# A change to a kernel

A Trainium2 kernel in raw Bass. Each change is traced through the code before it is run; then its result is given, and at the end why.

## The inputs

From the reference program:

~~~python
kernel_name = 'mk_gnn_resnorm_d1_gnn_r8_c74cbb'
_drawn_inputs = setup_inputs
def setup_inputs(seed: int=0):
    np.random.seed(seed)
    _w = jnp.asarray
    def _rec_inputs():
        import jax
        import jax.numpy as jnp
        _gk = jax.random.key(seed)
        x = -0.0003713 + 1 * jax.random.normal(jax.random.fold_in(_gk, 1), (6250, 256), jnp.float32)
        src = jax.random.randint(jax.random.fold_in(_gk, 2), (100000,), 0, 6250, jnp.int32)
        dst = jnp.minimum((6250 * jax.random.uniform(jax.random.fold_in(_gk, 3), (100000,)) ** 2.0).astype(jnp.int32), 49999)
        _o = jnp.argsort(dst, stable=True)
        src = src[_o]
        dst = dst[_o]
        edge_attr_64 = 0.000189758 + 1.00013 * jax.random.normal(jax.random.fold_in(_gk, 12), (100000, 64), jnp.float32)
        return (x, src, dst, edge_attr_64)
    x, src, dst, edge_attr_64 = _rec_inputs()
    def _L0_gnn_setup():
        import jax, jax.numpy as jnp
        import numpy as np
        N_NODES = 6250
        N_EDGES = 100000
        NODE_IN = 256
        EDGE_OUT = 64
        GLOBAL_IN = 128
        NODE_OUT = 256
        HIDDEN = 512
        N_GRAPHS = 64
        key = jax.random.key(seed)
        ks = jax.random.split(key, 8)
        x = jax.random.normal(ks[0], (N_NODES, NODE_IN), dtype=jnp.float32)
        edge_index = jax.random.randint(ks[1], (2, N_EDGES), 0, N_NODES, dtype=jnp.int64)
        edge_attr = jax.random.normal(ks[2], (N_EDGES, EDGE_OUT), dtype=jnp.float32)
        u = jax.random.normal(ks[3], (N_GRAPHS, GLOBAL_IN), dtype=jnp.float32)
        batch = jnp.sort(jax.random.randint(ks[4], (N_NODES,), 0, N_GRAPHS, dtype=jnp.int64))
        in_dim = NODE_IN + EDGE_OUT + GLOBAL_IN
        b1s = 1.0 / np.sqrt(in_dim)
        b2s = 1.0 / np.sqrt(HIDDEN)
        W1 = jax.random.uniform(ks[5], (in_dim, HIDDEN), dtype=jnp.float32, minval=-b1s, maxval=b1s)
        b1 = jnp.zeros((HIDDEN,), dtype=jnp.float32)
        W2 = jax.random.uniform(ks[6], (HIDDEN, NODE_OUT), dtype=jnp.float32, minval=-b2s, maxval=b2s)
        b2 = jnp.zeros((NODE_OUT,), dtype=jnp.float32)
        return {'x': x, 'edge_index': edge_index, 'edge_attr': edge_attr, 'u': u, 'batch': batch, 'W1': W1, 'b1': b1, 'W2': W2, 'b2': b2}
    _L0_gnn_all = _L0_gnn_setup()
    _L0_gnn_in = {k: v for k, v in _L0_gnn_all.items() if k in ('u', 'W1', 'b1', 'W2', 'b2')}
    del _L0_gnn_all
    return {'x': x, 'src': src, 'dst': dst, 'edge_attr_64': edge_attr_64, 'L0_gnn_u': _L0_gnn_in['u'], 'L0_gnn_W1': _L0_gnn_in['W1'], 'L0_gnn_b1': _L0_gnn_in['b1'], 'L0_gnn_W2': _L0_gnn_in['W2'], 'L0_gnn_b2': _L0_gnn_in['b2']}
def setup_inputs(seed=0):
    import zlib
    import numpy as np
    out = dict(_drawn_inputs(seed))
    spreads = {'L0_gnn_b1': (0.0, 0.1), 'L0_gnn_b2': (0.0, 0.1)}
    factors = {}
    for name, (base, spread) in spreads.items():
        noise = np.random.default_rng([zlib.crc32(name.encode()), seed]).standard_normal(out[name].shape)
        drawn = base * np.exp(spread * noise) if base else spread * noise
        out[name] = jnp.asarray(drawn.astype(out[name].dtype))
    for name, factor in factors.items():
        out[name] = (out[name] * factor).astype(out[name].dtype)
    return out
~~~

## The kernel

This version passes the check below. Parts that the changes do not touch are left out, as marked.

~~~python
from contextlib import ExitStack
import concourse.bass as bass
from concourse import mybir
F32 = mybir.dt.float32
F32R = mybir.dt.float32r
BF16 = mybir.dt.bfloat16
I16 = mybir.dt.int16
I32 = mybir.dt.int32
U32 = mybir.dt.uint32
ALU = mybir.AluOpType
ACT = mybir.ActivationFunctionType
AX = mybir.AxisListType
P = 128
NODES, DIM = 6250, 256
EDGES, FEAT = 100000, 64
HID = 512
EPS = 1e-5
NP = 125
COLS = NODES // NP
BUCKETS = COLS // 2
ROW = FEAT + 1
XPART = 112
KX = DIM // P
KH = HID // P
FULL = EDGES // P
PART_ROWS = EDGES - FULL * P
BT = 4
CB = 4
CT = BT * CB
CHUNKS = -(-(FULL + 1) // CT)
TILES = CHUNKS * CT
BATCHES = CHUNKS * CB
HALF_T = CT // 2
GROUP = 5
SLOTS = GROUP
assert (BT * P + BUCKETS * (GROUP - 1)) // GROUP <= P
MOST_GROUPS = (BT * P + BUCKETS * (GROUP - 1)) // GROUP
PART = 3 * FEAT + 4
AUX = FEAT + 4
ONE, NODE = 3 * FEAT, 3 * FEAT + 2
GROW = SLOTS * PART
SUPERS = (BATCHES * MOST_GROUPS + BUCKETS * (P - 1)) // P
ZERO_SUPER = SUPERS
TRASH = (SUPERS + 1) * P
TRASH_SLOTS = CB
ZTRASH = TRASH + TRASH_SLOTS * P
SORT_ROWS = ZTRASH + BUCKETS * P
E1 = BUCKETS + 1
PAD = 16
SOON = 24
MAGIC = 12582912.0
FAR = 1.0e6
BIN = BUCKETS * CT
BANK_COLS = 512 // ROW
PAIR_BANKS = -(-BUCKETS // BANK_COLS)
BANKS = 2 * PAIR_BANKS
SUP_BUFS = 4
SUP_TURNS = SUPERS // SUP_BUFS
DVE_SLOTS = 3
POOL_SLOT = 3
ACT_SLOT = 4
TURN = 3
TURNS = CHUNKS // TURN
assert CHUNKS == TURNS * TURN + 1
X_PIECES = 8
X_PIECE = COLS * DIM // X_PIECES
B2_FROM, B2_TO = 12, 37
assert (B2_TO - B2_FROM) * 2 == COLS
STEPS = COLS // 2
PAIR = 10
PAIRS = STEPS // PAIR
NW = 2 * NP
def build(nc, x, src, attr, u, w1, b1, w2, b2, out):
    sorted_rows = nc.dram_tensor("sorted_rows", [SORT_ROWS, GROW], BF16, kind="Internal").ap()
    first_d = nc.dram_tensor("first_d", [BATCHES, E1], BF16, kind="Internal").ap()
    jump_d = nc.dram_tensor("jump_d", [BATCHES, E1], F32, kind="Internal").ap()
    where_d = nc.dram_tensor("where_d", [2, 2 * P], I32, kind="Internal").ap()
    src_main = src[0:FULL * P].rearrange("(p t) -> p t", p=P)
    attr_main = attr[0:FULL * P, :].rearrange("(p t) f -> p (t f)", p=P)
    x_v = x.rearrange("(p c) d -> p (c d)", p=NP)
# ... lines 81 to 83 left out
    with ctx:
        def sb(name, shape, dt=F32):
            return ctx.enter_context(nc.sbuf_tensor(name, shape, dt))
        def edge_sb(name, shape, dt=F32):
            return edge_ctx.enter_context(nc.sbuf_tensor(name, shape, dt))
        def pb(name, shape, dt=F32):
            return ctx.enter_context(nc.psum_tensor(name, shape, dt))
        def sem(name):
            return ctx.enter_context(nc.semaphore(name))
        ident = sb("ident", [P, P])
        b2_all = sb("b2_all", [P, DIM])
        eps_col = sb("eps_col", [P, 1])
        where_row = sb("where_row", [1, 2 * 2 * P], I32)
        node_of = sb("node_of", [P, 2 * P], I16)
        pre = sb("pre", [P, COLS * HID // P * NP])
        stats = sb("stats", [P, 2, 2, 6])
        mv = sb("mv", [P, 2, 2, 2])
        std = sb("std", [P, 2, 2])
        rstd = sb("rstd", [P, 2, 2])
        shift = sb("shift", [P, 2, 2])
        rcount = sb("rcount", [P, COLS])
        zeros = sb("zeros", [P, P], BF16)
        w1x = edge_sb("w1x", [P, KX, HID])
        xt = edge_sb("xt", [P, KX, NP])
        u_col = edge_sb("u_col", [P, 1])
        b1_col = edge_sb("b1_col", [P, KH])
        hid_bias = edge_sb("hid_bias", [P, KH])
        x_stage = [edge_sb(f"x_stage{a}", [P, DIM]) for a in range(TURN)]
        tri = edge_sb("tri", [P, P], BF16)
        tri_strict = edge_sb("tri_strict", [P, P], BF16)
        ones = edge_sb("ones", [P, P], BF16)
        group_size = edge_sb("group_size", [P, P], BF16)
        place_of = edge_sb("place_of", [P, SLOTS * P], I16)
        pos = edge_sb("pos", [P, TILES])
        picked = edge_sb("picked", [P, BATCHES])
# ... lines 119 to 125 left out
        aux = [edge_sb(f"aux{a}", [P, CT, AUX], BF16) for a in range(TURN)]
        perm = [edge_sb(f"perm{s}", [P, BT, SLOTS * P], BF16) for s in range(CB)]
        payload = [edge_sb(f"payload{s}", [P, GROW], BF16) for s in range(CB)]
        lane_i = edge_sb("lane_i", [P, 1], I32)
# ... lines 130 to 155 left out
        H_AT = (COLS * KH * NP * 4 - CHUNKS * BIN * 2) // 4
        in_bucket = pre[:, H_AT:COLS * KH * NP].bitcast(BF16)
        def early(at, n):
            return pre[:, at:at + n]
# ... lines 160 to 168 left out
        jumps = early(jumps_at, BATCHES * E1)
        assert jumps_at + BATCHES * E1 <= H_AT
        xs = sb("xs", [P, COLS * DIM])
        means = sb("means", [P, COLS * FEAT])
        z_both = sb("z", [P, 2 * 2 * DIM])
        z = [z_both[:, b * 2 * DIM:(b + 1) * 2 * DIM] for b in range(2)]
        w2_raw = z_both[:, :]
        w2r = [sb(f"w2_{part}", [P, KH * DIM], F32R) for part in ("high", "low")]
        w1er = [sb(f"w1e_{part}", [FEAT, HID], F32R) for part in ("high", "low")]
        aggt = [[sb(f"aggt{b}_{part}", [FEAT, NW], F32R) for part in ("high", "low")] for b in range(2)]
        w1e_raw = means[0:FEAT, 0:HID]
        h_ctx = ExitStack()
        sup = [h_ctx.enter_context(nc.sbuf_tensor(f"sup{k}", [P, SLOTS, PART], BF16)) for k in range(SUP_BUFS)]
        onehot = [h_ctx.enter_context(nc.sbuf_tensor(f"onehot{k}", [P, SLOTS, 2 * P], BF16)) for k in range(SUP_BUFS)]
        apart = [h_ctx.enter_context(nc.sbuf_tensor(f"apart{k}", [P, 2 * P], BF16)) for k in range(2)]
        h_ctx.close()
        h_r = [[sb(f"h{b}_{part}", [P, KH * NW], F32R) for part in ("high", "low")] for b in range(2)]
        place_in = [sup[k][:, :, NODE:NODE + 2].bitcast(F32) for k in range(SUP_BUFS)]
        ps = pb("ps", [P, 8 * 512])
        def bank(k, n=512, at=0):
            return ps[:, k * 512 + at:k * 512 + at + n]
        count_p = bank(0, BIN)
        before_p = bank(1, CB * BUCKETS).rearrange("p (s b) -> p s b", s=CB)
        total_p = bank(2, BUCKETS)
        slot_p = [[bank(3 * a + r // 2, PART, r % 2 * 256) for r in range(SLOTS)] for a in range(2)]
        slots_p = [ps[:, 3 * a * 512:3 * a * 512 + SLOTS * 256].rearrange("p (r w) -> p r w", w=256)[:, :, 0:PART]
                   for a in range(2)]
        xt_p = bank(6, KX * NP)
        rank_p = bank(6, BIN)
        bias_p = bank(7, KH)
# ... lines 199 to 203 left out
        s_fill = sem("s_fill")
        s_const = sem("s_const")
        s_clear = sem("s_clear")
        s_src = sem("s_src")
# ... lines 208 to 233 left out
        s_pos = sem("s_pos")
        s_perm = sem("s_perm")
        s_sorted = sem("s_sorted")
        s_pay = sem("s_pay")
        s_sent = [sem(f"s_sent{s}") for s in range(CB)]
        s_x = [sem(f"s_x{a}") for a in range(TURN)]
        s_xt_p = sem("s_xt_p")
        s_xt = sem("s_xt")
        s_pre_p = sem("s_pre_p")
        s_pre = sem("s_pre")
        s_sup = [sem(f"s_sup{k}") for k in range(SUP_BUFS)]
        s_hot_d = sem("s_hot_d")
        s_hot_p = sem("s_hot_p")
        s_hot_a = sem("s_hot_a")
        s_apart = sem("s_apart")
        s_added = sem("s_added")
        s_table = sem("s_table")
        s_xs = sem("s_xs")
        s_xb = sem("s_xb")
        s_own_act = sem("s_own_act")
        s_own_dve = sem("s_own_dve")
        s_own_pool = sem("s_own_pool")
        s_w2 = sem("s_w2")
        s_rc = sem("s_rc")
        s_agg = sem("s_agg")
        s_aggt_p = sem("s_aggt_p")
        s_aggt = sem("s_aggt")
        s_aggt_lo = sem("s_aggt_lo")
        s_h_p = sem("s_h_p")
        s_hsum = sem("s_hsum")
        s_h = sem("s_h")
        s_relu = sem("s_relu")
        s_h_lo = sem("s_h_lo")
        s_w_hi = sem("s_w_hi")
# ... lines 268 to 277 left out
        PSUM_FREE = 2
        PERM_FREE = CB
        SUP_FREE = SUP_BUFS
        block = ctx.enter_context(nc.Block())
        @block.sync
        def _(sp):
# ... lines 284 to 288 left out
            def load_attr(a, c):
                sp.dma_start(attr_buf[a][:, 0, :, :].rearrange("p t f -> p (t f)"),
                             attr_main[:, bass.ds(c * (CT * FEAT), CT * FEAT)]).then_inc(s_attr[a], 16)
            def load_x(a, c):
                for lo, hi in ((0, XPART), (XPART, NP)):
                    sp.dma_start(x_stage[a][lo:hi, :], x_v[lo:hi, bass.ds(c * DIM, DIM)]).then_inc(s_x[a], 16)
            for a in range(TURN):
                load_attr(a, a)
            sp.dma_start(w1u, w1[DIM + FEAT:DIM + FEAT + P, :]).then_inc(s_w, 16)
            with nc.allow_non_contiguous_dma(reason="a vector down the partitions"):
                sp.dma_start(u_col[:, :], u[0, :].rearrange("(p o) -> p o", o=1)).then_inc(s_w, 16)
                sp.dma_start(b1_col[:, :], b1.rearrange("(k p) -> p k", p=P)).then_inc(s_w, 16)
            sp.dma_start(w1x[:, :, :], w1[0:DIM, :].rearrange("(k p) n -> p k n", p=P)).then_inc(s_w, 16)
            sp.dma_start(b2_all[:, :], b2.partition_broadcast(P)).then_inc(s_w, 16)
            for a in range(TURN):
                load_x(a, a)
# ... lines 305 to 318 left out
            def turn(m):
                for a in range(TURN):
                    sp.wait_ge(s_sorted, m * (TURN * CB) + (a * CB - (TURN - 1) * CB + PERM_FREE))
                    load_attr(a, m * TURN + a)
                    sp.wait_ge(s_xt_p, m * TURN + (a - TURN + 1))
                    load_x(a, m * TURN + a)
# ... lines 325 to 330 left out
            sp.wait_ge(s_where_out, 2 * 16)
            sp.dma_start(where_row[:, :], where_d.rearrange("w i -> (w i)").unsqueeze(0)).then_inc(s_where_in, 16)
            with sp.Fori(3, TURNS) as m:
                turn(m)
# ... lines 335 to 342 left out
            sp.wait_ge(s_where_in, 16)
            sp.wait_ge(s_pre, COLS + 1)
            sp.wait_ge(s_zero_super, 16)
            sp.wait_ge(s_zero_tail, 16 * BUCKETS)
            for s in range(CB):
                sp.wait_ge(s_sent[s], 16 * CHUNKS)
            row_regs = [sp.alloc_register(f"row_reg{k}") for k in range(SUP_BUFS)]
            def super_turn(m, count=SUP_BUFS):
                sp.load(row_regs[0:count], where_row[0:1, bass.ds(m * SUP_BUFS + 2 * P, count)])
                for k in range(count):
                    at = sp.snap(row_regs[k], min_val=0, max_val=ZERO_SUPER * P)
                    sp.wait_ge(s_added, m * SUP_BUFS + (k + 1))
                    sp.dma_start(sup[k][:, :, :].rearrange("p r w -> p (r w)"),
                                 sorted_rows[bass.ds(at, P), :]).then_inc(s_sup[k], 16)
            super_turn(0)
            with sp.Fori(1, X_PIECES + 1) as m:
                super_turn(m)
                for lo, hi in ((0, XPART), (XPART, NP)):
                    sp.dma_start(xs[lo:hi, bass.ds(m * X_PIECE - X_PIECE, X_PIECE)],
                                 x_v[lo:hi, bass.ds(m * X_PIECE - X_PIECE, X_PIECE)]).then_inc(s_xs, 16)
            sp.dma_start(w1e_raw, w1[DIM:DIM + FEAT, :]).then_inc(s_w2, 16)
            sp.dma_start(w2_raw.rearrange("p (k n) -> p k n", n=DIM), w2.rearrange("(k p) n -> p k n", p=P)
                         ).then_inc(s_w2, 16)
# ... lines 366 to 368 left out
            def store_step(g, b):
                sp.wait_ge(s_out, g * 2 + 2)
                for lo, hi in ((0, XPART), (XPART, NP)):
                    sp.dma_start(out_v[lo:hi, bass.ds(g * (2 * DIM), 2 * DIM)],
                                 z[b][lo:hi, :]).then_inc(s_store[b], 16)
# ... lines 374 to 376 left out
            sp.wait_ge(s_store[1], 32 * (STEPS // 2 + 1))
        @block.gpsimd
        def _(pool):
            nc.gpsimd.memset(src_i[:, FULL:TILES], 0).then_inc(s_fill, 1)
            nc.gpsimd.memset(ones[:, :], 1.0).then_inc(s_const, 1)
            nc.gpsimd.memset(tri[:, :], 1.0).then_inc(s_const, 1)
            nc.gpsimd.memset(tri_strict[:, :], 1.0).then_inc(s_const, 1)
            nc.gpsimd.memset(ident[:, :], 0.0).then_inc(s_const, 1)
            pool.wait_ge(s_const, 4)
            nc.gpsimd.affine_select(out=tri[:, :], in_=tri[:, :], compare_op=ALU.is_ge, fill=0.0,
                                    base=0, pattern=[[1, P]], channel_multiplier=-1).then_inc(s_const, 1)
            nc.gpsimd.affine_select(out=tri_strict[:, :], in_=tri_strict[:, :], compare_op=ALU.is_ge, fill=0.0,
                                    base=-1, pattern=[[1, P]], channel_multiplier=-1).then_inc(s_const, 1)
            nc.gpsimd.affine_select(out=ident[:, :], in_=ident[:, :], compare_op=ALU.not_equal, fill=1.0,
                                    base=0, pattern=[[-1, P]], channel_multiplier=1).then_inc(s_const, 1)
            nc.gpsimd.memset(one_chunk[:, :], 0.0).then_inc(s_const, 1)
            pool.wait_ge(s_const, 8)
            nc.gpsimd.memset(one_chunk[:, CHUNKS - 1:CHUNKS], 1.0).then_inc(s_const, 1)
            nc.gpsimd.memset(group_size[:, :], 0.0).then_inc(s_const, 1)
            nc.gpsimd.memset(zeros[:, :], 0.0).then_inc(s_const, 1)
            nc.gpsimd.memset(eps_col[:, :], EPS).then_inc(s_const, 1)
            nc.gpsimd.iota(lane_i[:, :], pattern=[[0, 1]], base=0, channel_multiplier=1).then_inc(s_const, 1)
            nc.gpsimd.iota(trash_i[:, :].rearrange("p (a s) -> p a s", s=TRASH_SLOTS),
                           pattern=[[0, BATCHES // TRASH_SLOTS], [P, TRASH_SLOTS]], base=TRASH,
                           channel_multiplier=1).then_inc(s_const, 1)
            nc.gpsimd.iota(ztrash_i[:, :], pattern=[[P, BUCKETS]], base=ZTRASH, channel_multiplier=1).then_inc(s_const, 1)
            nc.gpsimd.iota(super_i[:, :], pattern=[[P, 2]], base=0, channel_multiplier=1).then_inc(s_const, 1)
            nc.gpsimd.iota(place_of[:, :].rearrange("p (r q) -> p r q", q=P), pattern=[[1, SLOTS], [GROUP, P]], base=1,
                           channel_multiplier=0).then_inc(s_const, 1)
            nc.gpsimd.iota(node_of[:, :], pattern=[[1, 2 * P]], base=1, channel_multiplier=0).then_inc(s_const, 1)
            nc.gpsimd.memset(zero_rows[:, :], 0.0).then_inc(s_clear, 1)
            pool.wait_ge(s_const, 18)
            nc.gpsimd.affine_select(out=group_size[:, :], in_=group_size[:, :], compare_op=ALU.not_equal, fill=float(GROUP),
                                    base=0, pattern=[[-1, P]], channel_multiplier=1).then_inc(s_clear, 1)
            for a in range(TURN):
                nc.gpsimd.memset(aux[a][:, :, FEAT:FEAT + 1], 1.0).then_inc(s_clear, 1)
                nc.gpsimd.memset(aux[a][:, :, FEAT + 1:FEAT + 3], 0.0).then_inc(s_clear, 1)
            zeroed = 0
            for n in range(BATCHES):
                s = n % CB
                if n == 0:
                    pool.wait_ge(s_idx, 1)
                if n == SOON:
                    pool.wait_ge(s_idx, 2)
                pool.wait_ge(s_pay, n + 1 + PSUM_FREE)
                pool.indirect_dma_start(
                    out=sorted_rows, out_offset=bass.IndirectOffsetOnAxis(ap=idx[:, n:n + 1], axis=0),
                    in_=payload[s][:, :], in_offset=None).then_inc(s_sent[s], 16)
                if n >= SOON and n % 6 == 0 and zeroed < BUCKETS:
                    if zeroed == 0:
                        pool.wait_ge(s_idx, 3)
                    pool.indirect_dma_start(
                        out=sorted_rows, out_offset=bass.IndirectOffsetOnAxis(ap=zidx[:, zeroed:zeroed + 1], axis=0),
                        in_=zero_rows[:, :], in_offset=None).then_inc(s_zero_tail, 16)
                    zeroed += 1
            assert zeroed == BUCKETS
            def super_turn(m, count=SUP_BUFS):
                for k in range(count):
                    pool.wait_ge(s_sup[k], m * 16 + 16)
                    pool.wait_ge(s_added, m * SUP_BUFS + (k + 1))
                    pool.sem_inc(s_own_pool, 1)
                    nc.gpsimd.tensor_scalar(onehot[k][:, POOL_SLOT, :], node_of[:, :], place_in[k][:, POOL_SLOT, :], None,
                                            ALU.is_equal).then_inc(s_hot_p, 1)
            with pool.Fori(0, B2_FROM) as m:
                super_turn(m)
            pool.wait_ge(s_xs, 2 * 16 * X_PIECES)
            with pool.Fori(B2_FROM, B2_TO) as m:
                super_turn(m)
                for c in range(2):
                    column_x = xs[0:NP, bass.ds(m * (2 * DIM) + (c - 2 * B2_FROM) * DIM, DIM)]
                    nc.gpsimd.tensor_tensor(column_x, column_x, b2_all[0:NP, :], ALU.add).then_inc(s_xb, 1)
            with pool.Fori(B2_TO, SUP_TURNS) as m:
                super_turn(m)
            super_turn(SUP_TURNS, SUPERS - SUP_TURNS * SUP_BUFS)
            def low_hidden(g, b):
                for c in range(2):
                    at, end = c * KH * NP, (c + 1) * KH * NP
                    pool.wait_ge(s_relu, g * 2 + c + 1)
                    nc.gpsimd.tensor_tensor(h_r[b][1][:, at:end], pre[:, g * KH * NW + at:g * KH * NW + end],
                                            h_r[b][0][:, at:end].bitcast(F32), ALU.subtract).then_inc(s_h_lo, 1)
            pool.sem_inc(s_h_lo, 4)
            for g in range(STEPS):
                low_hidden(g, g % 2)
        @block.scalar
        def _(act):
            act.sem_inc(s_pay, PSUM_FREE)
            def node_column(a, c):
                nc.scalar.copy(aux[a][:, :, AUX - 1:AUX], node_at[:, bass.ds(c * CT, CT)].unsqueeze(2)
                               ).then_inc(s_aux, 1)
            def evacuate(c, s, first=False):
                if not first:
                    act.wait_ge(s_sent[s], c * 16)
                act.wait_ge(s_sorted, c * CB + (s + 1 + PERM_FREE))
                nc.scalar.copy(payload[s][:, :].rearrange("p (r w) -> p r w", w=PART), slots_p[s % 2]).then_inc(s_pay, 1)
            def save_xt(d):
                act.wait_ge(s_xt_p, d + 1)
                act.wait_ge(s_pre_p, d + 1)
                nc.scalar.copy(xt[:, :, :], xt_p.rearrange("p (k n) -> p k n", n=NP)).then_inc(s_xt, 1)
            def save_pre(d):
                act.wait_ge(s_pre_p, d + 2)
                act.sem_inc(s_own_act, 1)
                for k in range(KH):
                    last = nc.scalar.activation(pre[:, bass.ds(d * (KH * NP) + k * NP, NP)], pre_p[:, k * NP:(k + 1) * NP],
                                                ACT.Identity, bias=hid_bias[:, k:k + 1])
                last.then_inc(s_pre, 1)
            def chunk(c, a, first=False, last=False):
                evacuate(c, 0, first)
                if not first:
                    save_pre(c - 1)
                evacuate(c, 1, first)
                if not last:
                    node_column((a + 1) % TURN, c + 1)
                evacuate(c, 2, first)
                save_xt(c)
                evacuate(c, 3, first)
            act.sem_inc(s_pre_p, 1)
            act.wait_ge(s_node, 10)
            act.wait_ge(s_bias, 1)
            act.wait_ge(s_clear, 2 + 2 * TURN)
            node_column(0, 0)
            for a in range(TURN):
                chunk(a, a, first=(a == 0))
            with act.Fori(1, TURNS) as m:
                for a in range(TURN):
                    chunk(m * TURN + a, a)
            chunk(CHUNKS - 1, 0, last=True)
            for d in range(CHUNKS, COLS):
                save_pre(d - 1)
                save_xt(d)
            save_pre(COLS - 1)
            def super_turn(m, count=SUP_BUFS):
                for k in range(count):
                    act.wait_ge(s_sup[k], m * 16 + 16)
                    act.wait_ge(s_added, m * SUP_BUFS + (k + 1))
                    nc.scalar.activation(apart[k % 2][:, :], node_of[:, :], ACT.Abs, scale=-1.0,
                                         bias=place_in[k][:, ACT_SLOT, :]).then_inc(s_apart, 1)
                    act.wait_ge(s_apart, m * SUP_BUFS + (k + 1))
                    nc.scalar.activation(onehot[k][:, ACT_SLOT, :], apart[k % 2][:, :], ACT.Relu, scale=-1.0,
                                         bias=1.0).then_inc(s_hot_a, 1)
            with act.Fori(0, SUP_TURNS) as m:
                super_turn(m)
            super_turn(SUP_TURNS, SUPERS - SUP_TURNS * SUP_BUFS)
            act.wait_ge(s_w2, 2 * 16)
            nc.scalar.copy(w1er[0][:, :], w1e_raw).then_inc(s_w_hi, 1)
            nc.scalar.copy(w2r[0][:, :], w2_raw).then_inc(s_w_hi, 1)
            def save_aggt(g, b):
                act.wait_ge(s_aggt_p, g + (1 + PAIR))
                act.wait_ge(s_h_p, g + 1)
                nc.scalar.copy(aggt[b][0][:, :], aggt_p[b]).then_inc(s_aggt, 1)
            def relu(g, b):
                act.wait_ge(s_hsum, g * 2 + (2 + 4))
                act.wait_ge(s_y, g + 1)
                act.sem_inc(s_own_act, 1)
                nc.scalar.activation(h_r[b][0][:, :], pre[:, bass.ds(g * (KH * NW), KH * NW)], ACT.Relu).then_inc(s_h, 1)
                act.wait_ge(s_h, g + 1)
                act.sem_inc(s_own_act, 1)
                for c in range(2):
                    half = pre[:, bass.ds(g * (KH * NW) + c * (KH * NP), KH * NP)]
                    nc.scalar.activation(half, half, ACT.Relu).then_inc(s_relu, 1)
            def deviation(g, b):
                act.wait_ge(s_mv, g * 2 + 2)
                nc.scalar.activation(std[0:NP, b, :], mv[0:NP, b, :, 1], ACT.Sqrt,
                                     bias=eps_col[0:NP, :]).then_inc(s_std, 1)
            def normalize(g, b):
                act.wait_ge(s_shift, g + 1)
                for c in range(2):
                    nc.scalar.activation(z[b][0:NP, c * DIM:(c + 1) * DIM], z[b][0:NP, c * DIM:(c + 1) * DIM],
                                         ACT.Identity, scale=rstd[0:NP, b, c:c + 1],
                                         bias=shift[0:NP, b, c:c + 1]).then_inc(s_out, 1)
            def step(g, b, left=STEPS):
                deviation(g, b)
                if left > 3:
                    save_aggt(g + 3, 1 - b)
                if left > 2:
                    relu(g + 2, b)
                normalize(g, b)
# ... lines 553 to 563 left out
        def _(pe):
            pe.sem_inc(s_sorted, PERM_FREE)
            pe.wait_ge(s_const, 18)
            pe.wait_ge(s_bucket, 2 + BUCKETS)
            for c in range(CHUNKS):
# ... lines 569 to 587 left out
            def rank(c):
                rows = rank_p.rearrange("p (s t b) -> p b s t", s=CB, t=BT)
                hots = in_bucket[:, bass.ds(c * BIN, BIN)].rearrange("p (b s t) -> p b s t", s=CB, t=BT)
                nc.tensor.matmul(rows, tri[:, :], hots, start=True, stop=False)
                for earlier in range(1, BT):
                    nc.tensor.matmul(rows[:, :, :, earlier:BT], ones[:, :], hots[:, :, :, 0:BT - earlier],
                                     start=False, stop=False)
                begin = first_b[0:CHUNKS, :, 0:BUCKETS].rearrange("c s b -> c b s").unsqueeze(3).to_broadcast(
                    [CHUNKS, BUCKETS, CB, BT])
                nc.tensor.matmul(rows, group_size[0:CHUNKS, bass.ds(c, 1)].to_broadcast([CHUNKS, P]), begin,
                                 start=False, stop=True).then_inc(s_rank_p, 1)
            def transpose_x(d, m, a):
                pe.wait_ge(s_x[a], m * 32 + 32)
                for k in range(KX):
                    last = nc.tensor.transpose(xt_p[:, k * NP:(k + 1) * NP], x_stage[a][0:NP, k * P:(k + 1) * P],
                                               ident[0:NP, 0:NP])
                last.then_inc(s_xt_p, 1)
            def first_layer_x(d):
                pe.wait_ge(s_xt, d + 1)
                pe.wait_ge(s_pre, d + 1)
                for k in range(KH):
                    for c in range(KX):
                        last = nc.tensor.matmul(pre_p[:, k * NP:(k + 1) * NP], w1x[:, c, k * P:(k + 1) * P],
                                                xt[:, c, :], start=(c == 0), stop=(c == KX - 1))
                last.then_inc(s_pre_p, 1)
            def sort_batch(c, a, s):
# ... lines 614 to 626 left out
                last.then_inc(s_sorted, 1)
            def chunk(c, m, a, ranks=True, last=False):
                pe.wait_ge(s_aux, c + 1)
                sort_batch(c, a, 0)
                sort_batch(c, a, 1)
                sort_batch(c, a, 2)
                if not last:
                    pe.wait_ge(s_hx, c + 2)
                transpose_x(c, m, a)
                sort_batch(c, a, 3)
                first_layer_x(c)
                if ranks:
                    rank(c + 2)
# ... lines 640 to 643 left out
            rank(1)
            pe.sem_inc(s_pre, 1)
            with pe.Fori(0, TURNS - 1) as m:
                for a in range(TURN):
                    chunk(m * TURN + a, m, a)
            for a in range(TURN):
                chunk((TURNS - 1) * TURN + a, TURNS - 1, a, ranks=(a < TURN - 1))
            chunk(CHUNKS - 1, TURNS, 0, ranks=False, last=True)
            for d in range(CHUNKS, COLS):
                transpose_x(d, d // TURN, d % TURN)
                first_layer_x(d)
            pe.wait_ge(s_pay, BATCHES + PSUM_FREE)
            pe.wait_ge(s_pre, COLS + 1)
            for k in range(BANKS):
                nc.tensor.matmul(table_p[k], zeros[:, :], zeros[:, 0:1].to_broadcast([P, table_p[k].shape[1]]),
                                 start=True, stop=False)
            pe.sem_inc(s_added, SUP_FREE)
            pe.wait_ge(s_where_in, 16)
            table_regs = [pe.alloc_register(f"table_reg{k}") for k in range(SUP_BUFS)]
            def super_turn(m, count=SUP_BUFS):
                pe.load(table_regs[0:count], where_row[0:1, bass.ds(m * SUP_BUFS, count)])
                at = [pe.snap(table_regs[k], min_val=0, max_val=(PAIR_BANKS - 1) * 1024 + (BANK_COLS - 1) * ROW)
                      for k in range(count)]
                for k in range(count):
                    pe.wait_ge(s_hot_d, m * SUP_BUFS + (k + 1))
                    pe.wait_ge(s_hot_p, m * SUP_BUFS + (k + 1))
                    pe.wait_ge(s_hot_a, m * SUP_BUFS + (k + 1))
                    for r in range(SLOTS):
                        for h in range(2):
                            nodes = onehot[k][:, r, h * P:(h + 1) * P]
                            nc.tensor.matmul(ps[:, bass.ds(at[k] + h * 512, ROW)], nodes, sup[k][:, r, 2 * FEAT:ONE + 1],
                                             start=False, stop=False)
                            nc.tensor.matmul(ps[:, bass.ds(at[k] + h * 512, FEAT)], nodes, sup[k][:, r, 0:FEAT],
                                             start=False, stop=False)
                            last = nc.tensor.matmul(ps[:, bass.ds(at[k] + h * 512, FEAT)], nodes,
                                                    sup[k][:, r, FEAT:2 * FEAT], start=False, stop=False)
                    last.then_inc(s_added, 1)
            with pe.Fori(0, SUP_TURNS) as m:
                super_turn(m)
            super_turn(SUP_TURNS, SUPERS - SUP_TURNS * SUP_BUFS)
            for k in range(BANKS):
                last = nc.tensor.matmul(table_p[k], zeros[:, :], zeros[:, 0:1].to_broadcast([P, table_p[k].shape[1]]),
                                        start=False, stop=True)
            last.then_inc(s_table, 1)
            pe.wait_ge(s_w_lo, 2)
            pe.wait_ge(s_agg, BANKS)
            pe.sem_inc(s_aggt_p, PAIR)
            pe.sem_inc(s_h_p, 2)
            pe.sem_inc(s_y, 2)
            def transpose_means(g, b):
                pe.wait_ge(s_aggt_lo, g + 1)
                for c in range(2):
                    at = (g * 2 + c) * FEAT
                    last = nc.tensor.transpose(aggt_p[b][:, c * NP:(c + 1) * NP], means[0:NP, at:at + FEAT],
                                               ident[0:NP, 0:NP])
                last.then_inc(s_aggt_p, 1)
            def first_layer_edges(g, b):
                pe.wait_ge(s_aggt_lo, g + 3)
                pe.wait_ge(s_hsum, g * 2 + 2)
                for k in range(KH):
                    at = k // 2 * 512 + k % 2 * NW
                    for w_part, part in ((0, 0), (1, 0), (0, 1)):
                        last = nc.tensor.matmul(h_p[b][:, at:at + NW], w1er[w_part][:, k * P:(k + 1) * P],
                                                aggt[b][part][:, :], start=(w_part == part == 0), stop=(part == 1))
                last.then_inc(s_h_p, 1)
# ... lines 709 to 733 left out
        def _(dve):
# ... lines 735 to 742 left out
            dve.wait_ge(s_node, 2)
            nc.vector.tensor_scalar(work, src_f, 1.0 / COLS, -0.5 + 0.5 / COLS, ALU.mult, ALU.add).then_inc(s_node, 1)
            dve.wait_ge(s_node, 3)
            nc.vector.tensor_scalar(node_p, work, MAGIC, MAGIC, ALU.add, ALU.subtract).then_inc(s_node, 1)
            dve.wait_ge(s_node, 4)
            nc.vector.scalar_tensor_tensor(node_c, node_p, -float(COLS), src_f, ALU.mult, ALU.add).then_inc(s_node, 1)
            dve.wait_ge(s_node, 5)
            nc.vector.tensor_scalar(work, node_c, 0.5, -0.25, ALU.mult, ALU.add).then_inc(s_node, 1)
# ... lines 751 to 757 left out
            for b in range(BUCKETS):
                nc.vector.tensor_scalar(hots[:, :, b, :], bucket.rearrange("p (c t) -> p c t", t=CT), float(b), None,
                                        ALU.is_equal).then_inc(s_bucket, 1)
            nc.vector.scalar_tensor_tensor(work, src_f, -2.0, node_c, ALU.mult, ALU.add).then_inc(s_node, 1)
            dve.wait_ge(s_node, 8)
            nc.vector.scalar_tensor_tensor(work, work, float(P), node_p, ALU.mult, ALU.add).then_inc(s_node, 1)
            dve.wait_ge(s_node, 9)
            nc.vector.tensor_scalar(node_at[:, :], work, 1.0, None, ALU.add).then_inc(s_node, 1)
            def rest(h, a, loaded):
                dve.wait_ge(s_attr[a], loaded)
                at = slice(h * HALF_T, (h + 1) * HALF_T)
                high = attr_buf[a][:, 0, at, :].bitcast(BF16).rearrange("p t (f w) -> p t f w", w=2)[:, :, :, 1]
                nc.vector.tensor_tensor(attr_buf[a][:, 1, at, :], attr_buf[a][:, 0, at, :], high,
                                        ALU.subtract).then_inc(s_rest, 1)
            def low_part(c, h, a):
                dve.wait_ge(s_rest, c * 2 + (h + 1))
                at = slice(h * HALF_T, (h + 1) * HALF_T)
                middle = attr_buf[a][:, 1, at, :].bitcast(BF16).rearrange("p t (f w) -> p t f w", w=2)[:, :, :, 1]
                nc.vector.tensor_tensor(aux[a][:, at, 0:FEAT], attr_buf[a][:, 1, at, :], middle,
                                        ALU.subtract).then_inc(s_low, 1)
            def weigh_ranks(c):
                dve.wait_ge(s_rank_p, c + 1)
                nc.vector.tensor_tensor(hx[:, :].rearrange("p (t b) -> p b t", b=BUCKETS),
                                        rank_p.rearrange("p (t b) -> p b t", b=BUCKETS),
                                        in_bucket[:, bass.ds(c * BIN, BIN)].rearrange("p (b t) -> p b t", t=CT),
                                        ALU.mult).then_inc(s_hx, 1)
            def place(c):
                dve.wait_ge(s_hx, c + 1)
                nc.vector.tensor_reduce(pos[:, bass.ds(c * CT, CT)], hx[:, :].rearrange("p (t b) -> p t b", b=BUCKETS),
                                        AX.X, ALU.add).then_inc(s_pos, 1)
# ... lines 788 to 835 left out
            nc.vector.tensor_tensor(jump[0:CHUNKS, :, :], row_of[0:CHUNKS, :, 1:1 + E1], row_of[0:CHUNKS, :, 0:E1],
                                    ALU.subtract).then_inc(s_place, 1)
            dve.wait_ge(s_const, 18)
            nc.vector.tensor_copy(lane[:, 0:1], lane_i[:, :]).then_inc(s_pick, 1)
            nc.vector.tensor_scalar(lane[:, 1:2], lane_i[:, :], float(-P), None, ALU.add).then_inc(s_pick, 1)
            nc.vector.tensor_copy(trash[:, :], trash_i[:, :]).then_inc(s_pick, 1)
            nc.vector.tensor_copy(ztrash[:, :], ztrash_i[:, :]).then_inc(s_pick, 1)
            nc.vector.tensor_copy(super_f[:, :], super_i[:, :]).then_inc(s_pick, 1)
            def find_rows(k, lo, hi):
                dve.wait_ge(s_place_in[k], 2 * 16)
                dve.wait_ge(s_pick, 5 + 2 * k)
                n = (hi - lo) * E1
                nc.vector.scalar_tensor_tensor(chosen[:, 0:n], first[:, lo * E1:hi * E1], lane[:, 0:1],
                                               jumps[:, lo * E1:hi * E1], ALU.is_le, ALU.mult).then_inc(s_pick, 1)
                dve.wait_ge(s_pick, 6 + 2 * k)
                nc.vector.tensor_reduce(picked[:, lo:hi], chosen[:, 0:n].rearrange("p (j b) -> p j b", b=E1),
                                        AX.X, ALU.add).then_inc(s_pick, 1)
                dve.wait_ge(s_pick, 7 + 2 * k)
                nc.vector.scalar_tensor_tensor(idx[:, lo:hi], picked[:, lo:hi], lane[:, 0:1], trash[:, lo:hi],
                                               ALU.add, ALU.min).then_inc(s_idx, 1)
            weigh_ranks(0)
            place(0)
            def find_places(c, s):
                dve.wait_ge(s_pos, c + 1)
                dve.wait_ge(s_sorted, c * CB + (s + 1))
                for t in range(BT):
                    last = nc.vector.tensor_scalar(perm[s][:, t, :], place_of[:, :],
                                                   pos[:, bass.ds(c * CT + (s * BT + t), 1)], None, ALU.is_equal)
                last.then_inc(s_perm, 1)
            def chunk(c, a, loaded, look=None):
                ahead = (a + 1) % TURN
                find_places(c, 0)
                if look is not None:
                    find_rows(*look)
                if loaded is not None:
                    rest(0, ahead, loaded)
                find_places(c, 1)
                if loaded is not None:
                    low_part(c + 1, 0, ahead)
                find_places(c, 2)
                if loaded is not None:
                    weigh_ranks(c + 1)
                    rest(1, ahead, loaded)
                find_places(c, 3)
                if loaded is not None:
                    place(c + 1)
                    low_part(c + 1, 1, ahead)
# ... lines 883 to 906 left out
            nc.vector.tensor_scalar(where[:, 1, :], beyond[:, :], float(ZERO_SUPER), float(P), ALU.min,
                                    ALU.mult).then_inc(s_where, 1)
            nc.vector.tensor_scalar(column[:, :], bucket_at[:, :], float(BUCKETS - 1), None, ALU.min).then_inc(s_lookup, 1)
            dve.wait_ge(s_lookup, 9)
            nc.vector.tensor_scalar(bank_at[:, :], column[:, :], 1.0 / BANK_COLS, -0.5 + 0.5 / BANK_COLS, ALU.mult,
                                    ALU.add).then_inc(s_lookup, 1)
            dve.wait_ge(s_lookup, 10)
            nc.vector.tensor_scalar(bank_at[:, :], bank_at[:, :], MAGIC, MAGIC, ALU.add, ALU.subtract
                                    ).then_inc(s_lookup, 1)
            nc.vector.tensor_scalar(column[:, :], column[:, :], float(ROW), None, ALU.mult).then_inc(s_lookup, 1)
            dve.wait_ge(s_lookup, 12)
            nc.vector.scalar_tensor_tensor(where[:, 0, :], bank_at[:, :], float(1024 - BANK_COLS * ROW), column[:, :],
                                           ALU.mult, ALU.add).then_inc(s_where, 1)
            def turn(m):
                for a in range(TURN):
                    chunk(m * TURN + a, a, m * 16 + (16 if a < TURN - 1 else 32))
            with dve.Fori(1, TURNS - 1) as m:
                turn(m)
            chunk(CHUNKS - 4, 0, 16 * TURNS)
            chunk(CHUNKS - 3, 1, 16 * TURNS)
            chunk(CHUNKS - 2, 2, 16 * (TURNS + 2))
            chunk(CHUNKS - 1, 0, None)
            def super_turn(m, count=SUP_BUFS):
                for k in range(count):
                    dve.wait_ge(s_sup[k], m * 16 + 16)
                    dve.wait_ge(s_added, m * SUP_BUFS + (k + 1))
                    for r in range(DVE_SLOTS):
                        last = nc.vector.tensor_scalar(onehot[k][:, r, :], node_of[:, :], place_in[k][:, r, :], None,
                                                       ALU.is_equal)
                    last.then_inc(s_hot_d, 1)
            with dve.Fori(0, SUP_TURNS) as m:
                super_turn(m)
            super_turn(SUP_TURNS, SUPERS - SUP_TURNS * SUP_BUFS)
            dve.sem_inc(s_hsum, 4)
            dve.sem_inc(s_z, 4)
            dve.sem_inc(s_aggt_lo, 2)
            for b in range(2):
                dve.sem_inc(s_store[b], 32)
            for n, (low, whole, high) in enumerate(((w1er[1], w1e_raw, w1er[0]), (w2r[1], w2_raw, w2r[0]))):
                dve.wait_ge(s_w_hi, n + 1)
                nc.vector.tensor_tensor(low[:, :], whole, high[:, :].bitcast(F32), ALU.subtract).then_inc(s_w_lo, 1)
            dve.wait_ge(s_table, 1)
            def table_bank(k):
                lo = k // 2 * BANK_COLS
                hi = min(lo + BANK_COLS, BUCKETS)
                return lo, hi, table_p[k].rearrange("p (c r) -> p c r", r=ROW)
            counts = rcount[:, :].rearrange("p (b h) -> p h b", h=2)
            for k in range(BANKS):
                lo, hi, sums = table_bank(k)
                nc.vector.tensor_scalar(counts[:, k % 2, lo:hi].unsqueeze(2), sums[:, :, FEAT:ROW], 1.0, None, ALU.max
                                        ).then_inc(s_rc, 1)
            dve.wait_ge(s_rc, BANKS)
# ... lines 959 to 967 left out
            def hidden_sum(g, b):
                dve.wait_ge(s_h_p, g + 3)
                both = pre[:, bass.ds(g * (2 * KH * NP), 2 * KH * NP)].rearrange("p (c k n) -> p k c n", c=2, n=NP)
                for r in range(2):
                    nc.vector.tensor_tensor(
                        both[:, 2 * r:2 * r + 2, :, :],
                        h_p[b][:, r * 512:r * 512 + 2 * NW].rearrange("p (k c n) -> p k c n", k=2, c=2),
                        both[:, 2 * r:2 * r + 2, :, :], ALU.add).then_inc(s_hsum, 1)
            def low_means(g, b):
                dve.wait_ge(s_aggt, g + 1)
                nc.vector.tensor_tensor(aggt[b][1][:, :], aggt_p[b], aggt[b][0][:, :].bitcast(F32),
                                        ALU.subtract).then_inc(s_aggt_lo, 1)
            def moments(g, b, before):
# ... lines 981 to 987 left out
                for c in range(2):
                    nc.vector.bn_stats(stats[0:NP, b, c, :], z[b][0:NP, c * DIM:(c + 1) * DIM]).then_inc(s_stats, 1)
                dve.wait_ge(s_stats, g * 2 + 2)
                dve.sem_inc(s_own_dve, 1)
                for c in range(2):
                    nc.vector.bn_aggr(mv[0:NP, b, c, :], stats[0:NP, b, c, :]).then_inc(s_mv, 1)
            def finish_norm(g, b):
                dve.wait_ge(s_std, g + 1)
                nc.vector.reciprocal(rstd[0:NP, b, :], std[0:NP, b, :]).then_inc(s_rstd, 1)
                dve.wait_ge(s_rstd, g + 1)
                nc.vector.scalar_tensor_tensor(shift[0:NP, b, :], mv[0:NP, b, :, 0], -1.0, rstd[0:NP, b, :],
                                               ALU.mult, ALU.mult).then_inc(s_shift, 1)
            def step(m, s, left=STEPS):
                g = m * PAIR + s
                moments(g, s % 2, m * PAIR + s // 2 * 2)
                if left > 2:
                    hidden_sum(g + 2, s % 2)
                if left > 3:
                    low_means(g + 3, 1 - s % 2)
                finish_norm(g, s % 2)
            dve.wait_ge(s_xb, COLS)
            low_means(0, 0)
            low_means(1, 1)
# ... lines 1011 to 1018 left out
_INS = ["x", "src", "edge_attr_64", "L0_gnn_u", "L0_gnn_W1", "L0_gnn_b1", "L0_gnn_W2", "L0_gnn_b2"]
def kernel(**inputs):
# ... lines 1021 to 1026 left out
    for name in _INS:
        a = _np.ascontiguousarray(inputs[name])
        arrays[f"in_{name}"] = a
        args.append(nc.dram_tensor(f"in_{name}", a.shape, _mybir.dt.from_np(a.dtype), kind="ExternalInput").ap())
    out = nc.dram_tensor("out_0", (NODES, DIM), F32, kind="ExternalOutput").ap()
# ... lines 1032 to 1035 left out
~~~

## The check

Each version is built for the chip and then run in the instruction-level simulator with its race detector on. The run must end, and the outputs must be finite and agree with the reference within bounds. A version can fail by a data race, a semaphore race, a deadlock, NaN or inf, wrong values, a read of memory that it has not written, or a refusal by the build. The simulator fills memory that was never written with NaN and refuses most reads of bytes that still belong to an earlier tile.

## Change 1, to the kernel above

~~~diff
--- before.py
+++ after.py
@@ -56,16 +56,12 @@
 BANKS = 2 * PAIR_BANKS
 SUP_BUFS = 4
 SUP_TURNS = SUPERS // SUP_BUFS
-DVE_SLOTS = 3
-POOL_SLOT = 3
-ACT_SLOT = 4
+HOT_SLOTS = SLOTS + 1
 TURN = 3
 TURNS = CHUNKS // TURN
 assert CHUNKS == TURNS * TURN + 1
 X_PIECES = 8
 X_PIECE = COLS * DIM // X_PIECES
-B2_FROM, B2_TO = 12, 37
-assert (B2_TO - B2_FROM) * 2 == COLS
 STEPS = COLS // 2
 PAIR = 10
 PAIRS = STEPS // PAIR
@@ -94,7 +90,7 @@
         b2_all = sb("b2_all", [P, DIM])
         eps_col = sb("eps_col", [P, 1])
         where_row = sb("where_row", [1, 2 * 2 * P], I32)
-        node_of = sb("node_of", [P, 2 * P], I16)
+        node_of = sb("node_of", [P, 2 * P, HOT_SLOTS], BF16)
         pre = sb("pre", [P, COLS * HID // P * NP])
         stats = sb("stats", [P, 2, 2, 6])
         mv = sb("mv", [P, 2, 2, 2])
@@ -179,11 +175,10 @@
         w1e_raw = means[0:FEAT, 0:HID]
         h_ctx = ExitStack()
         sup = [h_ctx.enter_context(nc.sbuf_tensor(f"sup{k}", [P, SLOTS, PART], BF16)) for k in range(SUP_BUFS)]
-        onehot = [h_ctx.enter_context(nc.sbuf_tensor(f"onehot{k}", [P, SLOTS, 2 * P], BF16)) for k in range(SUP_BUFS)]
-        apart = [h_ctx.enter_context(nc.sbuf_tensor(f"apart{k}", [P, 2 * P], BF16)) for k in range(2)]
+        onehot = [h_ctx.enter_context(nc.sbuf_tensor(f"onehot{k}", [P, 2 * P, HOT_SLOTS], BF16)) for k in range(SUP_BUFS)]
+        places = [h_ctx.enter_context(nc.sbuf_tensor(f"places{k}", [P, HOT_SLOTS], BF16)) for k in range(SUP_BUFS)]
         h_ctx.close()
         h_r = [[sb(f"h{b}_{part}", [P, KH * NW], F32R) for part in ("high", "low")] for b in range(2)]
-        place_in = [sup[k][:, :, NODE:NODE + 2].bitcast(F32) for k in range(SUP_BUFS)]
         ps = pb("ps", [P, 8 * 512])
         def bank(k, n=512, at=0):
             return ps[:, k * 512 + at:k * 512 + at + n]
@@ -243,16 +238,13 @@
         s_pre = sem("s_pre")
         s_sup = [sem(f"s_sup{k}") for k in range(SUP_BUFS)]
         s_hot_d = sem("s_hot_d")
-        s_hot_p = sem("s_hot_p")
-        s_hot_a = sem("s_hot_a")
-        s_apart = sem("s_apart")
+        s_places = sem("s_places")
         s_added = sem("s_added")
         s_table = sem("s_table")
         s_xs = sem("s_xs")
         s_xb = sem("s_xb")
         s_own_act = sem("s_own_act")
         s_own_dve = sem("s_own_dve")
-        s_own_pool = sem("s_own_pool")
         s_w2 = sem("s_w2")
         s_rc = sem("s_rc")
         s_agg = sem("s_agg")
@@ -403,7 +395,7 @@
             nc.gpsimd.iota(super_i[:, :], pattern=[[P, 2]], base=0, channel_multiplier=1).then_inc(s_const, 1)
             nc.gpsimd.iota(place_of[:, :].rearrange("p (r q) -> p r q", q=P), pattern=[[1, SLOTS], [GROUP, P]], base=1,
                            channel_multiplier=0).then_inc(s_const, 1)
-            nc.gpsimd.iota(node_of[:, :], pattern=[[1, 2 * P]], base=1, channel_multiplier=0).then_inc(s_const, 1)
+            nc.gpsimd.iota(node_of[:, :, :], pattern=[[1, 2 * P], [0, HOT_SLOTS]], base=1, channel_multiplier=0).then_inc(s_const, 1)
             nc.gpsimd.memset(zero_rows[:, :], 0.0).then_inc(s_clear, 1)
             pool.wait_ge(s_const, 18)
             nc.gpsimd.affine_select(out=group_size[:, :], in_=group_size[:, :], compare_op=ALU.not_equal, fill=float(GROUP),
@@ -430,24 +422,10 @@
                         in_=zero_rows[:, :], in_offset=None).then_inc(s_zero_tail, 16)
                     zeroed += 1
             assert zeroed == BUCKETS
-            def super_turn(m, count=SUP_BUFS):
-                for k in range(count):
-                    pool.wait_ge(s_sup[k], m * 16 + 16)
-                    pool.wait_ge(s_added, m * SUP_BUFS + (k + 1))
-                    pool.sem_inc(s_own_pool, 1)
-                    nc.gpsimd.tensor_scalar(onehot[k][:, POOL_SLOT, :], node_of[:, :], place_in[k][:, POOL_SLOT, :], None,
-                                            ALU.is_equal).then_inc(s_hot_p, 1)
-            with pool.Fori(0, B2_FROM) as m:
-                super_turn(m)
             pool.wait_ge(s_xs, 2 * 16 * X_PIECES)
-            with pool.Fori(B2_FROM, B2_TO) as m:
-                super_turn(m)
-                for c in range(2):
-                    column_x = xs[0:NP, bass.ds(m * (2 * DIM) + (c - 2 * B2_FROM) * DIM, DIM)]
-                    nc.gpsimd.tensor_tensor(column_x, column_x, b2_all[0:NP, :], ALU.add).then_inc(s_xb, 1)
-            with pool.Fori(B2_TO, SUP_TURNS) as m:
-                super_turn(m)
-            super_turn(SUP_TURNS, SUPERS - SUP_TURNS * SUP_BUFS)
+            for c in range(COLS):
+                column_x = xs[0:NP, c * DIM:(c + 1) * DIM]
+                nc.gpsimd.tensor_tensor(column_x, column_x, b2_all[0:NP, :], ALU.add).then_inc(s_xb, 1)
             def low_hidden(g, b):
                 for c in range(2):
                     at, end = c * KH * NP, (c + 1) * KH * NP
@@ -504,15 +482,14 @@
                 save_pre(d - 1)
                 save_xt(d)
             save_pre(COLS - 1)
+            for k in range(SUP_BUFS):
+                act.wait_ge(s_sup[k], 16)
+                nc.scalar.activation(places[k][:, :], node_of[:, 0, :], ACT.Copy, scale=0.0).then_inc(s_places, 1)
             def super_turn(m, count=SUP_BUFS):
                 for k in range(count):
                     act.wait_ge(s_sup[k], m * 16 + 16)
-                    act.wait_ge(s_added, m * SUP_BUFS + (k + 1))
-                    nc.scalar.activation(apart[k % 2][:, :], node_of[:, :], ACT.Abs, scale=-1.0,
-                                         bias=place_in[k][:, ACT_SLOT, :]).then_inc(s_apart, 1)
-                    act.wait_ge(s_apart, m * SUP_BUFS + (k + 1))
-                    nc.scalar.activation(onehot[k][:, ACT_SLOT, :], apart[k % 2][:, :], ACT.Relu, scale=-1.0,
-                                         bias=1.0).then_inc(s_hot_a, 1)
+                    act.wait_ge(s_hot_d, m * SUP_BUFS + (k + 1))
+                    nc.scalar.copy(places[k][:, 0:SLOTS].unsqueeze(2), sup[k][:, :, PART - 1:PART]).then_inc(s_places, 1)
             with act.Fori(0, SUP_TURNS) as m:
                 super_turn(m)
             super_turn(SUP_TURNS, SUPERS - SUP_TURNS * SUP_BUFS)
@@ -665,12 +642,10 @@
                 at = [pe.snap(table_regs[k], min_val=0, max_val=(PAIR_BANKS - 1) * 1024 + (BANK_COLS - 1) * ROW)
                       for k in range(count)]
                 for k in range(count):
-                    pe.wait_ge(s_hot_d, m * SUP_BUFS + (k + 1))
-                    pe.wait_ge(s_hot_p, m * SUP_BUFS + (k + 1))
-                    pe.wait_ge(s_hot_a, m * SUP_BUFS + (k + 1))
+                    pe.wait_ge(s_hot_d, m * SUP_BUFS + (k + 1 + SUP_BUFS))
                     for r in range(SLOTS):
                         for h in range(2):
-                            nodes = onehot[k][:, r, h * P:(h + 1) * P]
+                            nodes = onehot[k][:, h * P:(h + 1) * P, r]
                             nc.tensor.matmul(ps[:, bass.ds(at[k] + h * 512, ROW)], nodes, sup[k][:, r, 2 * FEAT:ONE + 1],
                                              start=False, stop=False)
                             nc.tensor.matmul(ps[:, bass.ds(at[k] + h * 512, FEAT)], nodes, sup[k][:, r, 0:FEAT],
@@ -928,12 +903,12 @@
             chunk(CHUNKS - 1, 0, None)
             def super_turn(m, count=SUP_BUFS):
                 for k in range(count):
-                    dve.wait_ge(s_sup[k], m * 16 + 16)
+                    dve.wait_ge(s_places, m * SUP_BUFS + (k + 1 + SUP_BUFS))
                     dve.wait_ge(s_added, m * SUP_BUFS + (k + 1))
-                    for r in range(DVE_SLOTS):
-                        last = nc.vector.tensor_scalar(onehot[k][:, r, :], node_of[:, :], place_in[k][:, r, :], None,
-                                                       ALU.is_equal)
-                    last.then_inc(s_hot_d, 1)
+                    nc.vector.tensor_tensor(onehot[k][:, :, :], node_of[:, :, :],
+                                            places[k][:, :].unsqueeze(1).to_broadcast([P, 2 * P, HOT_SLOTS]),
+                                            ALU.is_equal).then_inc(s_hot_d, 1)
+            dve.sem_inc(s_hot_d, SUP_BUFS)
             with dve.Fori(0, SUP_TURNS) as m:
                 super_turn(m)
             super_turn(SUP_TURNS, SUPERS - SUP_TURNS * SUP_BUFS)
~~~

### Trace

1. The diff, hunk by hunk.
- Constants: `DVE_SLOTS`, `POOL_SLOT`, `ACT_SLOT`, `B2_FROM`, `B2_TO` go; `HOT_SLOTS = SLOTS + 1` = 6.
- `node_of` becomes `[P, 256, 6]` BF16 (512 to 3072 bytes).
- `onehot[k]` becomes `[P, 256, 6]`; `apart` goes; `places[k]` `[P, 6]` BF16 arrives; `place_in` goes.
- Semaphores: `s_hot_p`, `s_hot_a`, `s_apart`, `s_own_pool` go; `s_places` arrives.
- GpSimd: the iota fills BF16; the super loops go; 50 bias adds remain.
- ScalarE: four `Copy` fills of `places[k]`, then one copy per super.
- TensorE: one wait, `s_hot_d` offset by 4; weights read at step 6.
- VectorE: one `tensor_tensor` per super; `sem_inc(s_hot_d, SUP_BUFS)`.

2. Sizes. MOST_GROUPS = 612 // 5 = 122, CHUNKS = 49, BATCHES = 196, and SUPERS = 27087 // 128 = 211. So SUP_TURNS = 52, with a tail of 3.

3. Does SBUF still hold the late phase? Lasting tensors printed before `xs` are ident 512, b2 1024, eps 4, where_row 2048, node_of 3072, pre 100000, stats 96, mv 32, std, rstd and shift 48, rcount 200, zeros 256: 107292. Then xs 51200, means 12800, z 4096, w2r 8192, w1er 4096, aggt 4000 bring 191676. The overlay is sup 7840 + onehot 12288 + places 48 = 20176, total 211852. The Trainium skill's SBUF page gives about 208 KiB usable, 212992 bytes. Rounding each tensor to 32 bytes adds roughly 400. The printed tensors fit with under 1 KiB left; allocations among the omitted lines cannot be added.

4. Is the place value the same number? NODE = 194 and PART = 196. `aux` columns 65 and 66 are zero and column 67 holds the node in BF16, so the old F32 at 194:196 had a zero low half and this BF16 as its high half. `sup[k][:, :, PART - 1:PART]` reads column 195, the same value. `node_of` runs 1 to 256, all exact in BF16. Empty slots hold 0 and match nothing. Values agree.

5. Is the sixth column defined? `activation(places[k][:, :], node_of[:, 0, :], ACT.Copy, scale=0.0)` writes six zeros from finite ones. The compare therefore reads no unwritten element, and TensorE reads only r = 0 to 4. `node_of` precedes ScalarE's use: ScalarE waited for `s_clear, 2 + 2 * TURN`, and GpSimd waited for `s_const, 18` before its last clears.

6. Operand rules. VectorE takes two BF16 SBUF inputs starting on partition 0, with a zero step in the middle dimension. TensorE's stationary step is 6 elements, within the range for fast weight load. The `copy` shapes are `[P, 5, 1]` on both sides. Does the iota accept BF16 as output? Every other printed iota writes I16 or I32, and `lane_i`, `trash_i`, `super_i` are converted by VectorE afterwards. The Trainium skill does not say which dtypes the builder allows there, so a refusal stays a possibility.

7. Semaphore counts. VectorE adds 4 to `s_hot_d`, then one per super. For super n, ScalarE waits for n + 1. For n = 0 to 3 the first 4 suffice. For n = 4 it needs 5, meaning VectorE finished super 0, the previous reader of `places[0]`. For n = 208, the tail's first, it needs 209 = 4 + supers 0 to 204; right. VectorE waits for `s_places` n + 5: four fills plus n + 1 copies. TensorE waits for `s_hot_d` n + 5: 4 plus n + 1 compares. At n = 210 these are 215, equal to the totals.

8. Can it lock? ScalarE's fills need `s_sup[k]` 16. SP's first four loads need `s_added` 1 to 4, given by `pe.sem_inc(s_added, SUP_FREE)`. VectorE's addition of 4 needs nothing from ScalarE's super phase. TensorE then adds to `s_added` and SP loads super 4. No cycle appears.

9. May `sup[k]` be overwritten while ScalarE reads it? SP's load n waits for `s_added` n + 1, so TensorE finished super n - 4, which followed VectorE's compare, which followed ScalarE's copy. Closed by that chain. `onehot[k]` is rewritten only after the same count, `dve.wait_ge(s_added, ...)`.

10. GpSimd's adds. `s_xs` reaches 8 turns × 2 DMAs × 16 = 256 = `2 * 16 * X_PIECES`. Fifty disjoint columns give `s_xb` 50 = COLS. `b2_all` is loaded earlier on SP; its explicit wait is among omitted lines, while `s_xs` descends from SP's wait on `s_pre`. The `h_r` overlay covers the first 16000 bytes of the region and is written only after the table is summed.

11. Same-engine hazards on ScalarE. The fill writes all six elements of `places[k]`; super k then runs `nc.scalar.copy(places[k][:, 0:SLOTS].unsqueeze(2), ...)` over five of them. Between the two stand `s_sup[k]`, already met, and `s_hot_d` at k + 1, met by VectorE's addition of 4. Neither is raised by the fill. The fill raises `s_places`, yet ScalarE never waits on it. For k = 0 the sequence is fill 0, 1, 2, 3, copy 0, with no completion wait on fill 0.

12. Does queue order close step 11? The Trainium skill's PSUM page calls the ScalarE queue strict FIFO, but its VectorE page warns that a same-engine read-after-write needs a semaphore; for write-after-write on ScalarE it says nothing. The surrounding code waits at such places: `relu` puts `act.wait_ge(s_h, g + 1)` between an activation reading `pre` and one overwriting it, and GpSimd puts `pool.wait_ge(s_const, 8)` between two overlapping memsets of `one_chunk`. The removed code had `act.wait_ge(s_apart, ...)`. Later rewrites of `places[k]` are ordered through VectorE's `s_hot_d`; only the first four pairs lack this.

13. Are values harmed if the writes land in order? No: zeros first, then five places. The damage would be a reported unordered pair of writes, not a wrong number on a FIFO schedule.

14. Weighing. Arithmetic, counts, liveness and printed space hold. Two doubts remain. The first is the write-after-write on `places[k]`, for which no wait exists on any schedule. The second is the BF16 iota, which no printed line settles. The first rests on code evidence that overlapping accesses on one engine are otherwise waited for, so the forecast is a data race at ScalarE's first copies, with a pass close behind if in-order writes on one queue count as ordered.

Verdict before the run: it fails with a data race (chance of passing: 45 in 100).

### Result

The version was refused by the build.

~~~text
AssertionError: Small or non-integer dtypes are supported with allow_small_or_imprecise_dtypes but their behavior can be surprising
  line 1007, in kernel: build(nc, *args, out)
  line 370, in build: @block.gpsimd
  line 398, in _: nc.gpsimd.iota(node_of[:, :, :], pattern=[[1, 2 * P], [0, HOT_SLOTS]], base=1, channel_multiplier=0).then_inc(s_const, 1)
~~~

## Trying a fix

Step 6 found it: line 398's `iota` writes `node_of`, which change 1 made BF16, and the AssertionError refuses non-integer dtypes. `node_of` needs an integer dtype; I16 keeps the bytes, and VectorE converts on reading. Step 11's unordered pair gets its wait too.

~~~diff
--- before.py
+++ after.py
@@ -91,5 +91,5 @@
         eps_col = sb("eps_col", [P, 1])
         where_row = sb("where_row", [1, 2 * 2 * P], I32)
-        node_of = sb("node_of", [P, 2 * P, HOT_SLOTS], BF16)
+        node_of = sb("node_of", [P, 2 * P, HOT_SLOTS], I16)
         pre = sb("pre", [P, COLS * HID // P * NP])
         stats = sb("stats", [P, 2, 2, 6])
@@ -486,4 +486,5 @@
                 act.wait_ge(s_sup[k], 16)
                 nc.scalar.activation(places[k][:, :], node_of[:, 0, :], ACT.Copy, scale=0.0).then_inc(s_places, 1)
+            act.wait_ge(s_places, SUP_BUFS)
             def super_turn(m, count=SUP_BUFS):
                 for k in range(count):
~~~

The earlier kernel's `iota` wrote `node_of` as I16, so the assertion should be met. Values 1 to 256 stay exact and the size stays 3072 bytes. The added wait asks for 4, which the four fills supply, so it cannot lock and orders fills before copies. The remaining risks are a `tensor_tensor` with one I16 and one BF16 input, which no printed line uses, and a hidden fault in the new overlay. Chance of passing: 80 in 100.

The patched version passed the check.

The run confirms that the I16 `iota` builds and that the mixed I16 and BF16 compare gives right values; the patched version was not run on a chip. The patch cures the fault and gives up only the BF16 dtype of `node_of`. "needs an integer dtype" is too strong: the message says non-integer dtypes "are supported with allow_small_or_imprecise_dtypes". No run tested the added wait alone, so its need is not proven.

## Why change 1 failed

The rule comes from the message: an `iota` whose output dtype is small or non-integer is refused unless the call names the argument that permits it. Before the change the output was I16, which this build accepted. The assertion fires while the instruction is being created, so no value or order of events plays a part. The pattern yields 1 to 256, all exact in BF16.

On a chip. The build refuses this version, so no program exists and nothing reaches a chip.

The trace in hindsight. Step 6 put the right question, "Does the iota accept BF16 as output?", and left it as a possibility; step 14 then ranked a race detector finding above it, and that forecast was wrong. A refusal comes before any run, so if both faults were present the refusal was the one that would be reported. A hint was in print: `lane_i` is an I32 iota output converted by VectorE, `place_of` and the old `node_of` are I16, and no iota whose buffer declaration is printed wrote a float. The hint does not prove a refusal. Step 6 also goes too far with "Every other printed iota writes I16 or I32": the declarations of `trash_i`, `ztrash_i` and `super_i` are among the omitted lines.

The write-after-write on `places[k]` in step 11 stays open: the patched version orders it with `act.wait_ge(s_places, SUP_BUFS)`, and no version without that wait got as far as the race detector. Step 10 is loose: the order of `b2_all` before the adds was inferred, not shown by a printed wait.

To carry over. When a change gives the output of a GpSimd `iota` a small or non-integer dtype, such as BF16, expect the build to refuse it unless the call allows it: either keep an integer dtype that the build accepts and let the reader convert, or check that the call carries `allow_small_or_imprecise_dtypes=True` and that every generated value is exact in that dtype. A build refusal comes before, and hides, faults that only a run can show.
